# A change to a kernel

A Trainium2 kernel in raw Bass. Each change is traced through the code before it is run; then its result is given, and at the end why.

## The inputs

From the reference program:

~~~python
kernel_name = 'mk_audio_tower_d1_tok_aud1d768_r4_f2a7bf'
~~~

The reference program's inputs, by name, type and shape:

~~~text
x: float32 [16, 120000]
L0_tok_mel_filters: float32 [40, 51]
L0_tok_dct: float32 [13, 40]
L0_tok_w_proj: float32 [13, 192]
L0_tok_b_proj: float32 [192]
L0_attn_U_Q: float32 [96, 192]
L0_attn_V_Q: float32 [192, 96]
L0_attn_U_K: float32 [96, 192]
L0_attn_V_K: float32 [192, 96]
L0_attn_U_V: float32 [96, 192]
L0_attn_V_V: float32 [192, 96]
L0_attn_bias_q: float32 [192]
L0_attn_bias_k: float32 [192]
L0_attn_bias_v: float32 [192]
L0_attn_M_U: float32 [16, 64]
L0_attn_M_V: float32 [64, 16]
L0_ffn_gate_w: float32 [8, 192]
L0_ffn_gate_b: float32 [8]
L0_ffn_W1: float32 [8, 192, 192]
L0_ffn_B1: float32 [8, 192]
L0_ffn_W3: float32 [8, 192, 192]
L0_ffn_B3: float32 [8, 192]
L0_ffn_W2: float32 [8, 96, 192]
L0_ffn_B2: float32 [8, 192]
L0_ffn_Ws1: float32 [192, 192]
L0_ffn_Bs1: float32 [192]
L0_ffn_Ws3: float32 [192, 192]
L0_ffn_Bs3: float32 [192]
L0_ffn_Ws2: float32 [96, 192]
L0_ffn_Bs2: float32 [192]
~~~

## The kernel

This version passes the check below. Parts that the changes do not touch are left out, as marked.

~~~python
import concourse.bass as bass
from concourse import mybir
from contextlib import ExitStack
import itertools
B, T = 16, 120000
FRAME, STEP = 100, 160
NF = 1 + (T - FRAME) // STEP
BINS = FRAME // 2 + 1
NMEL, NMFCC = 40, 13
E, R, RM = 192, 96, 64
H, D = 12, 16
HG, G3 = 4, 3
TP, J = 125, 6
HC = 375
NX, I = 8, 96
NE1 = NX + 1
# ... lines 17 to 25 left out
MROWS = 2
HP = HG // 2
MSCALE = 32768.0
TILES = HG * J
LEAD = TILES + 8
NPAIR = B * G3 * TILES
PV_COLS = ((0, 188), (188, 375), (375, 563), (563, 750))
PV_FROM = HG + 1
# ... lines 34 to 43 stand in the diff
        tiles.append(("A", k) if k < a_tiles else ("M", k) if k == MT_AT and a_tiles > 15 else None)
        tiles.append(("B", k))
        if prep:
# ... lines 47 to 54 stand in the diff
    tiles += [("A", n - LEAD) for n in range(LEAD)] + [None]
    assert len(tiles) % 3 == 0
    return tiles
class Chain:
    def __init__(self, eng, sem, per):
        self.eng, self.sem, self.k, self.per, self.m = eng, sem, 0, per, 0
    def begin(self, m):
        self.m, self.k = m, 0
    def link(self, ins):
        self.k += 1
        ins.then_inc(self.sem, 1)
        self.eng.wait_ge(self.sem, self.per * self.m + self.k)
    def end(self):
        assert self.per == self.k, (self.per, self.k)
def build(nc, x, melT, dct, w_proj, b_proj, vqT, uqh, vkT, uk, vvT, uv, bqh, bk, bv, muT, mv, gwT, gb,
# ... lines 70 to 73 left out
    with ctx:
        def sb(name, shape, dt):
            return ctx.enter_context(nc.sbuf_tensor(name, shape, dt))
        def sem(name):
            return ctx.enter_context(nc.semaphore(name))
        h0_dram = nc.dram_tensor("h0_scratch", (B, TP, J * E), fp32, kind="Internal").ap()
        qk_dram = nc.dram_tensor("qk_scratch", (B, 2, 2, E, NF), fp16, kind="Internal").ap()
        v_dram = nc.dram_tensor("v_scratch", (B, TP, J * H * 32), fp32, kind="Internal").ap()
        idf = sb("idf", [128, 128], fp32)
        idh = sb("idh", [128, 128], fp16)
        big = sb("big", [128, 2 * HG * NF], fp32)
# ... lines 85 to 87 left out
        frT = big[0:FRAME, o_:o_ + NF]
        power = big[0:FRAME, o_ + NF:o_ + 2 * NF]
        logm = big[0:64, o_ + 2 * NF:o_ + 3 * NF]
# ... lines 91 to 96 left out
        qs = sb("qs", [128, G3, HP * NF], fp16)
        ks = sb("ks", [128, G3, HP * NF], fp16)
        parts = sb("parts", [128, 4, 2, NF], fp16)
        rest = sb("rest", [128, 2, NF], fp32)
        xA = sb("xA", [128, NF], fp32)
        xB = sb("xB", [128, NF], fp32)
        V = sb("V", [TP, G3, J, HG, 32], fp32)
        vtmp = sb("vtmp", [TP, J, H, 32], fp32)
        OT = sb("OT", [128, NF], fp32)
        x2Ah = sb("x2Ah", [128, NF], fp16)
        x2Al = sb("x2Al", [128, NF], fp16)
        x2B = sb("x2B", [128, NF], fp16)
# ... lines 109 to 112 left out
        gwh = sb("gwh", [128, 2, NX], fp16)
        gwl = sb("gwl", [128, 2, NX], fp16)
# ... lines 115 to 119 left out
        h1s = sb("h1s", [128, 2, 2, HC], fp32)
        hh = rest[:, 0, :].rearrange("p (n c) -> p n c", n=2)
        xg = sb("xg", [128, HC], fp32)
        xl = rest[:, 1, 0:HC]
        th = sb("th", [128, HC], fp32)
        ga = rest[:, 1, HC:NF]
        gt = sb("gt", [128, 2, HC], fp32)
        gg = sb("gg", [128, 3, HC], fp32)
# ... lines 128 to 133 stand in the diff
        wst0 = sb("wst0", [128, 2 * NFF], fp32)
        wst1 = sb("wst1", [128, 2 * NFF], fp32)
        dfts = sb("dfts", [FRAME, FRAME], fp32)
        melS = sb("melS", [FRAME, NMEL], fp32)
        wc = sb("wc", [64, E], fp32)
        lneps = sb("lneps", [128, 1], fp32)
        neghalf = sb("neghalf", [TP, J], fp32)
        idle = sb("idle", [1, 64], fp32)
# ... lines 142 to 154 left out
        lg = sb("lg", [TP, J, NX], fp32)
        sc = sb("sc", [TP, J, NX], fp32)
        sbia = sb("sbia", [TP, J, NX], fp32)
        rj = sb("rj", [TP, 4, J], fp32)
        r4 = sb("r4", [TP, 4, TILES], fp32)
        cmp1 = sb("cmp1", [TP, J, NX * NX], fp32)
        cmp2 = sb("cmp2", [TP, J, NX * NX], fp32)
        rank = sb("rank", [TP, J, NX], fp32)
# ... lines 163 to 167 left out
        gbb = sb("gbb", [TP, NX], fp32)
# ... lines 169 to 183 left out
        gstage = tmp(128, 2 * NX)
        assert o_ <= 4 * 2 * NF // 2
        ps = ctx.enter_context(nc.psum_tensor("ps", [128, 8, 512], fp32))
        def slot(s, rows=128, n=HC):
            return ps[0:rows, 2 * s:2 * s + 2, 0:n]
        tok_loaded, const_loaded, late_loaded = sem("tok_loaded"), sem("const_loaded"), sem("late_loaded")
        w_loaded, w_seen, w_split = [sem(f"w_loaded{i}") for i in range(2)], sem("w_seen"), sem("w_split")
        setup_dve, setup_pe, setup_copied, setup_pool = sem("setup_dve"), sem("setup_pe"), sem("setup_copied"), sem("setup_pool")
        setup_amax, scales_ready, ch_pool = sem("setup_amax"), sem("scales_ready"), sem("ch_pool")
        fr_loaded = [sem(f"fr_loaded{i}") for i in range(4)]
        fr_turned, frT_ready, dft_done, power_ready = sem("fr_turned"), sem("frT_ready"), sem("dft_done"), sem("power_ready")
        mel_done, log_ready, h0_done, h0_copied = sem("mel_done"), sem("log_ready"), sem("h0_done"), sem("h0_copied")
        h0_stored = [sem(f"h0_stored{i}") for i in range(2)]
        hp_loaded, ha_loaded = sem("hp_loaded"), sem("ha_loaded")
        var1_ready, ln1_ready, x_turned = sem("var1_ready"), sem("ln1_ready"), sem("x_turned")
        xA_ready, xB_ready, proj_done, part1_ready = sem("xA_ready"), sem("xB_ready"), sem("proj_done"), sem("part1_ready")
        parts_ready, qk_scaled = sem("parts_ready"), sem("qk_scaled")
        parts_stored, v_ready, v_stored = sem("parts_stored"), sem("v_ready"), sem("v_stored")
        v_loaded = [sem(f"v_loaded{g}") for g in range(G3)]
        stacks_loaded = [sem(f"stacks_loaded{g}") for g in range(G3)]
        maxrows_loaded = [sem(f"maxrows_loaded{g}") for g in range(G3)]
        a_done, max_done, b_done, exp_done, pv_done = sem("a_done"), sem("max_done"), sem("b_done"), sem("exp_done"), sem("pv_done")
        mparts_ready, max_turned, mT_ready = sem("mparts_ready"), sem("max_turned"), sem("mT_ready")
# ... lines 207 to 212 stand in the diff
        xg_ready, tanh_ready, g_ready, w2_done = sem("xg_ready"), sem("tanh_ready"), sem("g_ready"), sem("w2_done")
        y_added, y_stored = sem("y_added"), sem("y_stored")
        h_added, pow2_done, ch_route, ch_ln1, ch_dup = (sem(n) for n in ("h_added", "pow2_done", "ch_route", "ch_ln1", "ch_dup"))
        ch_setup, ch_pre, ch_att, ch_norm, ch_ffn, ch_ln2 = (sem(n) for n in ("ch_setup", "ch_pre", "ch_att", "ch_norm", "ch_ffn", "ch_ln2"))
        def wait(eng, s, value):
            if not isinstance(value, int) or value > 0:
                eng.wait_ge(s, value)
        MUL, ADD, SUB, MAX, MIN = ALU.mult, ALU.add, ALU.subtract, ALU.max, ALU.min
        tok_loads = [
            (idf[:], ident), (dfts[:], dft), (melS[0:BINS, :], melT), (melS[BINS:FRAME, :], melT[1:BINS - 1, :]),
# ... lines 223 to 228 left out
        late_loads = [
            (gstage[:, 0:NX], gwT[0:128, :]), (gstage[0:64, NX:2 * NX], gwT[128:E, :]), (gstage[64:128, NX:2 * NX], gwT[128:E, :]),
# ... lines 231 to 233 left out
            (t4[:], tri4.broadcast_to([TP, 16])), (t8[:], tri8.broadcast_to([TP, 64])), (gbb[:], gb.broadcast_to([TP, NX])),
        ]
        wloads = [(0, w1, 0), (0, w1, 1), (1, w3, 0), (1, w3, 1)] * 2
        def tile_read(tile, b, g):
            kind, k = tile[0], tile[1]
            if kind == "A":
                return max_done, 72 * b + 24 * g + k + LEAD + 1
            if kind == "B":
                return exp_done, 72 * b + 24 * g + k + 1
# ... lines 243 to 249 stand in the diff
            return (parts_ready, 4 * m + k - 1) if k < 6 else (v_ready, 3 * m + k - 5)
        PLAIN, FIRST = schedule(), first_schedule()
        SECTIONS = (schedule(prep=True), PLAIN, schedule(pre=2))
        LAST_A = 2 * TILES - LEAD
        def in_slot(tiles):
            return [(tile, p % 3) for p, tile in enumerate(tiles) if tile is not None]
        block = ctx.enter_context(nc.Block())
        @block.sync
        def _(sp):
            def load_frames(b, q):
                src = x[bass.ds(b, 1), :].rearrange("o (p j s) -> (o p) j s", p=TP, j=J)[:, :, 0:FRAME]
                sp.dma_start(frames[:, q], src).then_inc(fr_loaded[q], 16)
            def store_h0(b, q):
                sp.wait_ge(h0_copied, b + 1)
                dst = h0_dram[bass.ds(b, 1)].rearrange("o p e -> (o p) e")
                sp.dma_start(dst, h0t[:, q % 2, :]).then_inc(h0_stored[q % 2], 16)
            load_frames(0, 0)
            for dst, src in tok_loads[:3]:
                sp.dma_start(dst, src).then_inc(tok_loaded, 16)
            for q in range(1, 4):
                load_frames(q, q)
            for dst, src in late_loads:
                sp.dma_start(dst, src).then_inc(late_loaded, 16)
            for q in range(4):
                store_h0(q, q)
# ... lines 275 to 281 stand in the diff
            for q in range(4):
                store_h0(B - 4 + q, q)
            for q in range(2):
                sp.wait_ge(h0_stored[q], 16 * (B // 2))
            def h0_row(m):
                return h0_dram[bass.ds(m, 1)].rearrange("o p (j e) -> (o p) j e", j=J)
            def load_hP(m):
                wait(sp, x_turned, 2 * m)
                sp.dma_start(hP, h0_row(m)).then_inc(hp_loaded, 16)
            def load_hA(m):
                wait(sp, hA_free, m)
                wait(sp, ln2_ready, m)
                sp.dma_start(hA, h0_row(m)).then_inc(ha_loaded, 16)
            def store_parts(m):
                sp.wait_ge(parts_ready, 4 * (m + 1))
                for t in range(4):
# ... lines 298 to 300 left out
                    sp.dma_start(dst, parts[0:rows, t]).then_inc(parts_stored, 16)
            def store_v(m):
                sp.wait_ge(v_ready, 3 * (m + 1))
                dst = v_dram[bass.ds(m, 1)].rearrange("o p c -> (o p) c")
                sp.dma_start(dst, vtmp[:].rearrange("p j h c -> p (j h c)")).then_inc(v_stored, 16)
            def load_stacks(m, g):
                free_at = None if isinstance(m, int) and m == 0 else sp.snap(72 * m + 24 * g - 48)
                used_at = None if isinstance(m, int) and m == 0 else sp.snap(18 * m + 6 * g - 12)
                if g == 0:
                    sp.wait_ge(parts_stored, 64 * (m + 1))
                if free_at is not None:
                    sp.wait_ge(b_done, free_at)
                h0 = g * HG * D
                for i, (stack, order) in enumerate(((ks, KPARTS), (qs, QPARTS))):
                    for q in range(2):
                        for s, part in enumerate(order):
                            src = qk_dram[bass.ds(m, 1), 1 - i, part, h0:h0 + HG * D, :].rearrange("o (c r d) t -> (o r) d c t", r=2, d=D)[q]
                            dst = stack[64 * q + D * s:64 * q + D * s + D, g, :].rearrange("p (c t) -> p c t", c=HP)
                            sp.dma_start(dst, src).then_inc(stacks_loaded[g], 16)
                if g == 0:
                    sp.wait_ge(v_stored, 16 * (m + 1))
                if used_at is not None:
                    sp.wait_ge(pv_done, used_at)
                src = v_dram[bass.ds(m, 1)].rearrange("o p (j c) -> (o p) j c", j=J)[:, :, 128 * g:128 * g + 128]
                sp.dma_start(V[:, g].rearrange("p j h c -> p j (h c)"), src).then_inc(v_loaded[g], 16)
            def load_maxrows(m, g):
                sp.wait_ge(mT_ready, 3 * m + g + 1)
                for q in range(2):
                    for c in range(MROWS):
                        r0, n = TILES * c + HP * J * q, HP * J
                        dst = qs[64 * q + KROWS + c:64 * q + KROWS + c + 1, g, :].rearrange("o (r t) -> o r t", r=n)
                        sp.dma_start(dst, mTs[r0:r0 + n, :]).then_inc(maxrows_loaded[g], 16)
            def store_y(m):
                for n in range(2):
                    sp.wait_ge(y_added, 2 * m + n + 1)
                    dst = out[bass.ds(m, 1)].rearrange("o (p j) e -> (o p) j e", j=J)[:, 3 * n:3 * n + 3, :]
                    sp.dma_start(dst, hB[:, 3 * n:3 * n + 3, :]).then_inc(y_stored, 16)
# ... lines 338 to 359 left out
            store_parts(0)
            store_v(0)
            sp.wait_ge(setup_dve, 1)
            for g in range(G3):
                load_stacks(0, g)
            load_hP(2)
            load_maxrows(0, 0)
            store_parts(1)
# ... lines 368 to 374 stand in the diff
            body(B - 1, do_pre=False, nxt=False)
            store_y(B - 1)
            sp.wait_ge(y_stored, 32 * B)
        @block.gpsimd
        def _(pool):
            def load_w(n):
                _, w, rem = wloads[n]
# ... lines 382 to 394 left out
            nc.gpsimd.memset(cw[:, :, NX:NX + 1], 1.0).then_inc(setup_pool, 1)
# ... lines 396 to 412 left out
            def ffn_norm(m):
# ... lines 414 to 417 left out
                wait(pool, y_stored, 32 * m)
# ... lines 419 to 448 left out
            def route(m):
# ... lines 450 to 454 left out
                fold(rj[:, 1, :, None], sbia[:], NX)
                L(P_.tensor_tensor(rj[:, 2, :], rj[:, 1, :], negone[:], op=ALU.pow))
                L(P_.tensor_tensor(sc[:], sc[:], rj[:, 2, :, None].broadcast_to([TP, J, NX]), op=MUL))
                L(P_.tensor_tensor(sbia[:], sc[:], gbb[:, None, :].broadcast_to([TP, J, NX]), op=ADD))
# ... lines 459 to 467 left out
                ranks(sbia[:], NX, t8, rank[:])
                take_wait()
                L(P_.tensor_scalar(rank[:], rank[:], 2.0, None, ALU.is_lt))
                wait(pool, comb_turned, m)
                L(P_.tensor_tensor(cw[:, :, 0:NX], sc[:], rank[:], op=MUL))
# ... lines 473 to 501 left out
                    add_attention(b - 1, 2)
                    ffn_norm(b - 1)
                    route(b - 1)
                add_attention(b, 0)
                if do_pre:
                    pre_norm(b + 2)
                add_attention(b, 1)
# ... lines 509 to 515 stand in the diff
            add_attention(B - 1, 2)
            ffn_norm(B - 1)
            route(B - 1)
        @block.scalar
        def _(act):
            def halves(t):
                return t.rearrange("p (n c) -> p n c", n=2)
            for dst, src in tok_loads[3:]:
# ... lines 524 to 527 left out
            def square(b):
                act.wait_ge(dft_done, b + 1)
                if not isinstance(b, int):
                    act.wait_ge(mel_done, b)
                nc.scalar.activation(halves(power), slot(0, FRAME), ACT.Square).then_inc(power_ready, 1)
            def log(b):
                act.wait_ge(mel_done, b + 1)
                if not isinstance(b, int):
                    act.wait_ge(h0_done, b)
# ... lines 537 to 543 stand in the diff
                if i < 2:
                    act.wait_ge(x_turned, 2 * m + i + 1)
                    if i == 0:
                        wait(act, proj_done, 7 * m)
                        nc.scalar.activation(halves(xA[:]), slot(s), ACT.Copy).then_inc(xA_ready, 1)
                    else:
                        nc.scalar.activation(halves(xB[0:65, :]), slot(s, 65), ACT.Copy).then_inc(xB_ready, 1)
                elif i < 6:
# ... lines 552 to 554 left out
                    if t == 0:
                        wait(act, parts_stored, 64 * m)
                    nc.scalar.activation(halves(parts[0:rows, t, 0, :]), slot(s, rows), ACT.Copy).then_inc(part1_ready, 1)
                else:
                    q = i - 6
                    act.wait_ge(proj_done, 7 * m + q + 5)
                    if q == 0:
                        wait(act, v_stored, 16 * m)
                    src = ps[0:TP, 2 * s, 0:2 * E].rearrange("p (j h d) -> p j h d", j=2, h=H)
                    nc.scalar.activation(vtmp[:, 2 * q:2 * q + 2, :, 0:D], src, ACT.Copy).then_inc(v_ready, 1)
            def prep_tile(m, i, s):
                act.wait_ge(x2_turned, 2 * m + i + 1)
                raw, hi = ((xA, x2Ah), (xB, x2B))[i]
                if i == 0:
                    wait(act, h3_done, U * m)
# ... lines 570 to 575 stand in the diff
                for j in range(3 * step, 3 * step + 3):
                    ins = nc.scalar.activation(hn2[:, j, 0:E], hA[:, j, :], ACT.Identity, bias=nmr[:, j:j + 1], scale=rstd[:, 1, j:j + 1])
                if step == 1:
                    ins.then_inc(ch_dup, 1)
                    act.wait_ge(ch_dup, m + 1)
                    nc.scalar.activation(hn2[:, :, E:256], hn2[:, :, 128:E], ACT.Copy).then_inc(ln2_ready, 1)
            def gate_exp(m):
                act.wait_ge(logits_ready, m + 1)
                nc.scalar.activation(sc[:], lg[:], ACT.Exp).then_inc(gexp_ready, 1)
            def copy_outputs(b, g):
                act.wait_ge(pv_done, 18 * b + 6 * g + 6)
                wait(act, o_turned, 3 * b + g)
                nc.scalar.activation(halves(OT[:]), slot(3), ACT.Copy).then_inc(o_copied, 1)
            def att(b, g, tiles, before=None, hold=False):
                for tile, s in in_slot(tiles):
                    k = tile[1]
# ... lines 592 to 603 stand in the diff
                    act.wait_ge(b_done, 72 * b + 24 * g + k + 1)
                    wait(act, pv_done, 18 * b + 6 * g + i - 1)
                    nc.scalar.activation(probs[:, i % 2, 2 * c:2 * c + 2, HC * n:HC * n + HC], slot(s, TP), ACT.Exp,
                                         scale=wsc[0:TP, 21:22]).then_inc(exp_done, 1)
                    if k == 1 and before is not None:
                        copy_outputs(*before)
                if not hold:
                    copy_outputs(b, g)
            def ffn(m, outputs=None, turn_at=1):
                for u in range(U):
# ... lines 614 to 618 left out
                    for s in range(2):
                        ins = nc.scalar.activation(h1s[0:rows, u % 2, s, :], ps[0:rows, s, 0:HC], ACT.Identity,
# ... lines 621 to 624 left out
                    if u == turn_at:
                        act.wait_ge(comb_turned, m + 1)
                        wait(act, comb_spread, U * m)
                        nc.scalar.activation(halves(cTb[:]), slot(3, 4 * NE1), ACT.Copy)
                        wait(act, w2_done, U * m)
                        nc.scalar.activation(halves(cT[:]), slot(3, NE1), ACT.Copy).then_inc(combT_ready, 1)
# ... lines 631 to 633 left out
                first, last = isinstance(b, int) and b == 0, isinstance(b, int) and b == B - 1
                att(b, 0, sections[0], None if first else (b - 1, 2), hold=True)
                att(b, 1, sections[1], (b, 0), hold=not first)
                if not first:
                    ffn(b - 1, (b, 1))
                att(b, 2, sections[2], hold=not last)
            for tile, s in in_slot(FIRST):
                if tile[0] == "P":
# ... lines 642 to 648 stand in the diff
            for step in range(2):
# ... lines 650 to 655 stand in the diff
        def _(dve):
            V_ = nc.vector
            su = Chain(dve, ch_setup, 0)
            V_.memset(logm[32:64, :], 1.0)
            su.link(V_.memset(lneps[:], 1e-6))
            V_.memset(wmx[:], 0.0)
            V_.memset(mpart[:], 0.0)
            V_.memset(ks[:].rearrange("p g c -> p (g c)"), MSCALE)
            def setup_copy(n, dst, rows, cols, scale=1.0):
                dve.wait_ge(setup_pe, n)
                V_.tensor_scalar(dst, ps[0:rows, 7, 0:cols], scale, None, MUL).then_inc(setup_copied, 1)
# ... lines 667 to 670 left out
            V_.tensor_copy(idh[:], idf[:]).then_inc(setup_dve, 1)
# ... lines 672 to 686 left out
            def scales():
# ... lines 688 to 702 left out
                for half in range(2):
                    s_, h_, l_ = gstage[:, NX * half:NX * half + NX], gwh[:, half, :], gwl[:, half, :]
# ... lines 705 to 708 left out
            def copy_frames(b):
                dve.wait_ge(fr_turned, b + 1)
                wait(dve, dft_done, b)
                V_.tensor_copy(frT.rearrange("p (n c) -> p n c", n=2), slot(0, FRAME)).then_inc(frT_ready, 1)
            def copy_h0(b, q, stored):
# ... lines 714 to 716 left out
                V_.tensor_copy(h0t[:, q, :].rearrange("p (n c) -> p n c", n=3), ps[0:TP, 4:7, 0:2 * E]).then_inc(h0_copied, 1)
# ... lines 718 to 742 left out
            for b in range(6):
                copy_frames(b + 1)
                for n in range(3 * b + 1, min(3 * b + 4, len(setups))):
                    setup_copy(n + 1, *setups[n])
                copy_h0(b, b % 2, 16 * (b // 2) if b >= 2 else None)
                if b < 2:
                    largest(2 * b)
                    largest(2 * b + 1)
                if b == 2:
                    largest_all()
                if b == 3:
# ... lines 754 to 760 stand in the diff
            copy_frames(B - 1)
            for q in range(2):
                copy_h0(B - 2 + q, q, 16 * (B // 2 - 1))
            def pre_rest(m, t, s):
                rows = 128 if t % 2 == 0 else E - 128
                dve.wait_ge(part1_ready, 4 * m + t + 1)
                hi, lo = (parts[0:rows, t, c, :].rearrange("p (n c) -> p n c", n=2) for c in range(2))
                V_.tensor_tensor(lo, slot(s, rows), hi, op=SUB).then_inc(parts_ready, 1)
            def amax(a, s, n):
                dve.wait_ge(a_done, a + 1)
                V_.tensor_reduce(negp[:, 2 * n:2 * n + 2], slot(s, TP), axis=AX.X, op=MAX, negate=True).then_inc(max_done, 1)
            def max_parts(G):
                cha.begin(G)
                dve.wait_ge(max_done, 24 * G + 24)
                wait(dve, max_turned, G)
                halves = negp[:].rearrange("p (r h q) -> p r h q", h=2, q=2)
                cha.link(V_.tensor_tensor(negm[:].rearrange("p (q r) -> p r q", q=2), halves[:, :, 0, :], halves[:, :, 1, :], op=MIN))
# ... lines 778 to 780 left out
            def copy_mT(G, s, a, before):
# ... lines 782 to 786 left out
                V_.tensor_copy(mTs[:], ps[0:2 * TILES, 2 * s + 1, 384:384 + 63].bitcast(fp16)[:, 0:TP]).then_inc(mT_ready, 1)
            def norm(b, g, step):
                G = 3 * b + g
                o4 = ps[0:TP, 6:8, 0:128 * J // 2].rearrange("p n (q c) -> p n q c", q=TILES // 2)
                if step == 0:
# ... lines 792 to 794 left out
                    wait(dve, h_added, G)
# ... lines 796 to 810 left out
                    dve.wait_ge(ln1_ready, min(m + 3, B) if isinstance(m, int) else m + 3)
                    ln_var(chl, XS ** -2, var2_ready)
                    chl.end()
            def ffn_low(m, i):
                dve.wait_ge(x2hi_ready, 2 * m + i + 1)
                if i == 0:
                    V_.tensor_tensor(x2Al[:], xA[:], x2Ah[:], op=SUB).then_inc(x2lo_ready, 1)
                else:
# ... lines 819 to 825 stand in the diff
                chf.link(V_.tensor_reduce(rj[:, 0, :], lg[:], axis=AX.X, op=MAX))
                V_.tensor_tensor(lg[:], lg[:], rj[:, 0, :, None].broadcast_to([TP, J, NX]), op=SUB).then_inc(logits_ready, 1)
            def att(b, g, tiles, pre=False):
                before = None if (isinstance(b, int) and b == 0 and g == 0) else (b, g - 1) if g > 0 else (b - 1, 2)
                for tile, s in in_slot(tiles):
                    kind, k = tile[0], tile[1]
                    if k == MT_AT and kind in "AM":
                        copy_mT(3 * b + g + 1, s, 72 * b + 24 * g + k + LEAD if kind == "A" else None,
                                (maxrows_loaded[g], 64 * (b + 1)))
                    if kind == "A":
# ... lines 836 to 842 stand in the diff
                            norm(*before, 0)
                            norm(*before, 1)
                        if ("F", 0) in tiles:
                            if 5 <= k < 9:
                                ffn_norm(b - 1, k - 5)
                            if k in (15, 16):
                                ffn_low(b - 1, k - 15)
                        if pre and 6 <= k < 10:
                            pre_norm(b + 2, k - 6)
                        t = PRE_RESTS.get(k)
                        if ("P", 0, 2) in tiles and t is not None:
                            pre_rest(b + 2, t, dict(in_slot(tiles))[("P", t + 2, 2)])
            def swiglu(m, u):
# ... lines 856 to 859 left out
                for s in range(2):
                    ins = V_.scalar_tensor_tensor(hh[0:rows, s, :], ps[0:rows, 2 + s, 0:HC], fb[0:rows, 3, s * CH + c:s * CH + c + 1],
# ... lines 862 to 873 left out
            def weigh(m, u):
# ... lines 875 to 879 left out
                V_.tensor_tensor(gg[0:rows, u % 3, :], ps[0:rows, 4, 0:HC], gt[0:rows, u % 2, :], op=MUL).then_inc(g_ready, 1)
            def add_y(m, n):
# ... lines 882 to 884 left out
                V_.tensor_tensor(v, ps[0:TP, 5:8, 0:E], v, op=ADD).then_inc(y_added, 1)
# ... lines 886 to 903 left out
            for tile, s in in_slot(FIRST):
                kind, k = tile[0], tile[1]
                if kind == "A":
# ... lines 907 to 909 left out
                    amax(n, s, n % TILES)
                    if n == TILES - 1:
                        max_parts(0)
                if kind == "P" and 3 <= k < 7:
                    pre_rest(tile[2], k - 3, (s - 1) % 3)
                if kind == "P" and k == 2 and tile[2] == 0:
                    for step in range(4):
# ... lines 917 to 923 stand in the diff
            for step in range(2):
                norm(B - 1, 2, step)
            for step in range(4):
# ... lines 927 to 933 stand in the diff
            def mm(o, l, r, start=True, stop=True):
                return nc.tensor.matmul(o, l, r, start=start, stop=stop)
            def b7(rows, c0, c1):
                return ps[0:rows, 7, c0:c1]
            pe.wait_ge(tok_loaded, 16 * len(tok_loads))
            mm(b7(NMEL, 0, E), dct_s, wp_s).then_inc(setup_pe, 1)
            def setup_product(n):
# ... lines 941 to 943 left out
                if n == 2:
                    ins = mm(b7(D, 0, D), muT_s, mv_s)
                elif n == 3:
                    for h in range(H):
                        ins = mm(b7(R, D * h, D * h + D), uqh_s[:, R * h:R * h + R], mm_s)
                elif n == 4:
                    for h in range(H):
                        ins = mm(b7(1, D * h, D * h + D), bqh_s[:, h:h + 1], mm_s)
                else:
                    l, r_ = ((vqT_s, uq2), (vkT_s, uk_s), (vvT_s, uv_s))[(n - 5) // 2]
                    ins = mm(b7(128, 0, E), l[:, 0:128], r_) if n % 2 == 1 else mm(b7(64, 0, E), l[:, 128:E], r_)
                ins.then_inc(setup_pe, 1)
            pe.wait_ge(setup_dve, 1)
            def halves(s, rows, l, r):
                for q in range(2):
                    ins = mm(slot(s, rows)[:, q, :], l, r[:, HC * q:HC * q + HC])
                return ins
            def turn_frames(b, q, loaded):
# ... lines 962 to 964 left out
                for j in range(J):
                    ins = nc.tensor.transpose(ps[0:FRAME, j // 3, TP * (j % 3):TP * (j % 3) + TP], frames[:, q, j, :], idf[0:TP, 0:TP])
                ins.then_inc(fr_turned, 1)
            def transform(b):
                pe.wait_ge(frT_ready, b + 1)
                halves(0, FRAME, dfts[:], frT).then_inc(dft_done, 1)
            def energies(b):
# ... lines 972 to 974 left out
                halves(1, NMEL, melS[:], power).then_inc(mel_done, 1)
            def project(b):
# ... lines 977 to 979 left out
                for j in range(J):
                    ins = mm(ps[0:TP, 4 + j // 2, E * (j % 2):E * (j % 2) + E], logm[0:NMEL + 1, TP * j:TP * j + TP], wc[0:NMEL + 1, :])
# ... lines 982 to 987 left out
                if setup[1]:
                    setup_product(setup[1])
                transform(b + 1)
                if setup[2]:
                    setup_product(setup[2])
                project(b)
            turn_frames(0, 0, 16)
# ... lines 995 to 1001 stand in the diff
            project(B - 1)
            pe.wait_ge(h0_copied, B)
            pe.wait_ge(setup_copied, 10)
            pe.wait_ge(qk_scaled, 2)
            def turn(src, c0, cols, s):
                for j in range(J):
                    ins = nc.tensor.transpose(ps[0:cols, 2 * s + j // 3, TP * (j % 3):TP * (j % 3) + TP], src[:, j, c0:c0 + cols], idf[0:TP, 0:TP])
                return ins
            def pre_tile(m, i, s):
# ... lines 1011 to 1014 left out
                elif i < 6:
# ... lines 1016 to 1020 left out
                    for q in range(2):
                        mm(slot(s, rows)[:, q, :], w[:, 0, f0:f0 + rows], xA[:, HC * q:HC * q + HC], True, False)
                        ins = mm(slot(s, rows)[:, q, :], w[0:65, 1, f0:f0 + rows], xB[0:65, HC * q:HC * q + HC], False, True)
                    ins.then_inc(proj_done, 1)
                else:
                    for j in (2 * i - 12, 2 * i - 11):
                        o = ps[0:TP, 2 * s, E * (j % 2):E * (j % 2) + E]
                        mm(o, xA[:, TP * j:TP * j + TP], wv[:, 0, :], True, False)
                        ins = mm(o, xB[0:65, TP * j:TP * j + TP], wv[0:65, 1, :], False, True)
                    ins.then_inc(proj_done, 1)
            def prep_tile(m, i, s):
                if i < 2:
# ... lines 1033 to 1050 stand in the diff
                    r = slice(64 * q, 64 * q + KROWS)
                    ins = mm(slot(s, TP)[:, q, :], qs[r, g, NF * c + TP * j:NF * c + TP * j + TP],
                             ks[r, g, NF * c + HC * n2:NF * c + HC * n2 + HC])
                ins.then_inc(a_done, 1)
            def b_tile(g, k, s):
                i, n, c = k // HG, k % HG // HP, k % HP
                for q in range(2):
                    r = slice(64 * q, 64 * q + KROWS + MROWS)
                    ins = mm(slot(s, TP)[:, q, :], ks[r, g, NF * c + TP * i:NF * c + TP * i + TP],
                             qs[r, g, NF * c + HC * n:NF * c + HC * n + HC])
                ins.then_inc(b_done, 1)
            def turn_maxima(G, s):
                pe.wait_ge(mparts_ready, G + 1)
                nc.tensor.transpose(ps[0:3 * TILES, 2 * s + 1, 384:384 + 63].bitcast(fp16)[:, 0:TP],
                                    mpart[:].rearrange("p c r -> p (c r)"), idh[0:TP, 0:TP]).then_inc(max_turned, 1)
            def pv(b, g, i, part):
                if part == 0:
                    pe.wait_ge(exp_done, 72 * b + 24 * g + 4 * i + 4)
                    if i == 0:
                        wait(pe, norm_done, 3 * b + g)
                        pe.wait_ge(v_loaded[g], 16 * (b + 1))
                c0, c1 = PV_COLS[part]
                q = c0 // HC
                for h in range(HG):
                    ins = mm(ps[32 * h:32 * h + 32, 6 + q, c0 - HC * q:c1 - HC * q], V[:, g, i, h, :], probs[:, i % 2, h, c0:c1],
                             i == 0 and c0 % HC == 0, i == J - 1 and c1 % HC == 0)
                if part == len(PV_COLS) - 1:
                    ins.then_inc(pv_done, 1)
            def turn_outputs(G):
                pe.wait_ge(o_copied, G + 1)
                for j in range(J):
                    ins = nc.tensor.transpose(ps[0:TP, 6 + j // 3, 128 * (j % 3):128 * (j % 3) + 128], OT[:, TP * j:TP * j + TP], idf[:])
                ins.then_inc(o_turned, 1)
            def slot_read(tiles, p, b, g, before):
                while p >= 3:
                    p -= 3
                    if tiles[p] is not None:
                        return wait(pe, *tile_read(tiles[p], b, g))
                if before is not None:
                    tiles, b, g = before
                    return slot_read(tiles, len(tiles) + p, b, g, None)
# ... lines 1092 to 1094 left out
            def att(b, g, tiles, before, tail=None, pending=None, hold=False):
                first = isinstance(b, int) and b == 0 and g == 0
                for p, tile in enumerate(tiles):
                    if tile is None:
                        continue
                    kind, k, s = tile[0], tile[1], p % 3
                    slot_read(tiles, p, b, g, before)
                    if k == MT_AT and kind in "AM":
                        turn_maxima(3 * b + g + 1, s)
                    if kind == "A":
# ... lines 1105 to 1108 left out
                    if kind == "P":
                        pre_tile(b + tile[2], k, s)
                    if kind == "F":
                        prep_tile(b - 1, k, s)
                    if kind == "B":
# ... lines 1114 to 1118 left out
                    if pending is not None and kind in "AB" and k < 2:
                        if ("A", k) in tiles:
                            pv_parts(*pending, (PV_LAST[2 * k + (kind == "B")],))
                        elif kind == "B":
                            pv_parts(*pending, PV_LAST[2 * k:2 * k + 2])
                    if kind == ("A" if ("A", k) in tiles else "B") and k > PV_FROM:
# ... lines 1125 to 1127 left out
                    if tail is not None and k == 0 and kind in "AB":
                        if ("A", 0) not in tiles:
                            ffn_tail(tail, 0)
                        ffn_tail(tail, 0 if kind == "A" else 1)
# ... lines 1132 to 1134 left out
            def first_product(m, u, which, s):
                n, c = u // CH, u % CH
                rows = min(128, NFF - 128 * c)
                t = slice(HC * n, HC * n + HC)
                for q in range(2):
                    f = slice(NFF * q + 128 * c, NFF * q + 128 * c + rows)
                    o = slot(s, rows)[:, q, :]
                    mm(o, wAh[:, which, f], x2Ah[:, t], True, False)
                    mm(o, wAl[:, which, f], x2Ah[:, t], False, False)
                    mm(o, wAh[:, which, f], x2Al[:, t], False, False)
                    mm(o, wBh[:, which, f], x2B[:, t], False, False)
                    ins = mm(o, wBl[:, which, f], x2B[:, t], False, True)
                return ins
            def spread(m, u):
# ... lines 1149 to 1154 left out
                mm(ps[0:rows, 4, 0:HC], selb[:, 128 * c:128 * c + rows], cTb[:, HC * n:HC * n + HC]).then_inc(comb_spread, 1)
            def second_product(m, u):
                n, c = u // CH, u % CH
                rows = min(128, NFF - 128 * c)
                if c == 0:
                    if n == 1:
                        pe.wait_ge(y_added, 2 * m + 1)
                    for jj in range(3):
                        t = slice(HC * n + TP * jj, HC * n + TP * jj + TP)
                        mm(ps[0:TP, 5 + jj, 0:E], cT[:, t], b2s[:], True, False)
                pe.wait_ge(g_ready, U * m + u + 1)
                for jj in range(3):
                    ins = mm(ps[0:TP, 5 + jj, 0:E], gg[0:rows, u % 3, TP * jj:TP * jj + TP], w2s[0:rows, c, :], False, c == CH - 1)
                ins.then_inc(w2_done, 1)
            def ffn(m, before=None, turn_at=1):
                for u in range(U):
                    if u > 0:
                        pe.wait_ge(h1_copied, U * m + u)
                    elif before is not None:
# ... lines 1174 to 1179 left out
                    if u == turn_at:
                        pe.wait_ge(comb_ready, m + 1)
                        for j in range(J):
                            ins = nc.tensor.transpose(ps[0:72, 6 + j // 3, TP * (j % 3):TP * (j % 3) + TP], cw[:, j, :], idf[0:TP, 0:TP])
# ... lines 1184 to 1214 left out
            for p, tile in enumerate(FIRST):
# ... lines 1216 to 1218 left out
                if tile[0] == "P":
                    pre_tile(tile[2], tile[1], p % 3)
                else:
                    n = tile[1] + LEAD
                    if n % TILES == 0:
                        pe.wait_ge(stacks_loaded[n // TILES], 192)
                    if n == TILES + 2:
                        turn_maxima(0, p % 3)
# ... lines 1227 to 1233 stand in the diff
            pe.wait_ge(exp_done, NPAIR)
# ... lines 1235 to 1241 stand in the diff
ROUTE_OPS = 34
def kernel(**inputs):
    import numpy as np
    import concourse.bacc as bacc
    from concourse.bass_utils import run_bass_kernel_spmd
    def a(name):
        return np.asarray(inputs[name])
    def both(per_expert, shared):
        cols = []
        for s in range(2):
            p = per_expert[:, :, s::2]
            cols += [p.transpose(1, 0, 2).reshape(p.shape[1], NX * I), shared[:, s::2]]
# ... lines 1254 to 1269 left out
    arrays = dict(
# ... lines 1271 to 1277 left out
        w2=np.concatenate([a(f + "W2").reshape(NX * I, E), a(f + "Ws2")]), b2=np.concatenate([a(f + "B2"), a(f + "Bs2")[None]]),
# ... lines 1279 to 1283 left out
    for name, v in arrays.items():
        v = np.ascontiguousarray(v)
        fed["in_" + name] = v
        aps[name] = nc.dram_tensor("in_" + name, v.shape, mybir.dt.from_np(v.dtype), kind="ExternalInput").ap()
    aps["out"] = nc.dram_tensor("out", (B, NF, E), mybir.dt.float32, kind="ExternalOutput").ap()
    build(nc, **aps)
    return run_bass_kernel_spmd(nc, [fed], core_ids=[0]).results[0]["out"]
~~~

## The check

Each version is built for the chip and then run in the instruction-level simulator with its race detector on. The run must end, and the outputs must be finite and agree with the reference within bounds. A version can fail by a data race, a semaphore race, a deadlock, NaN or inf, wrong values, a read of memory that it has not written, or a refusal by the build. The simulator fills memory that was never written with NaN and refuses most reads of bytes that still belong to an earlier tile.

## Change 1, to the kernel above

~~~diff
--- before.py
+++ after.py
@@ -34,10 +34,10 @@
 PV_LAST = range(len(PV_COLS) * (J - 1), len(PV_COLS) * J)
 TURN_O = 3
 MT_AT = 18
-NPRE, NPREP = 9, 3
+NPRE, NPREP = 9, 4
 PRE_AFTER = {2: (0, 1), 6: (2,), 8: (3,), 10: (4,), 12: (5,), 14: (6,), 16: (7,), 19: (8,)}
 PRE_RESTS = {k + 1: tiles[0] - 2 for k, tiles in PRE_AFTER.items() if 2 <= tiles[0] < 6}
-PREP_AFTER = {14: (0, 1), 19: (2,)}
+PREP_AFTER = {14: (0, 1), 18: (2,), 20: (3,)}
 def schedule(prep=False, pre=None, a_tiles=TILES):
     tiles = []
     for k in range(TILES):
@@ -47,8 +47,7 @@
             tiles += [("F", i) for i in PREP_AFTER.get(k, ())]
         if pre is not None:
             tiles += [("P", i, pre) for i in PRE_AFTER.get(k, ())]
-    assert len(tiles) % 3 == 0
-    return tiles
+    return tiles + [None] * (-len(tiles) % 3)
 def first_schedule():
     tiles = [("P", i, 0) for i in range(NPRE)]
     tiles += [("P", i, 1) for i in range(NPRE)]
@@ -128,6 +127,7 @@
         selb = sb("selb", [4 * NE1, CH * 128], bf16)
         cTb = sb("cTb", [4 * NE1, NF], bf16)
         cT = sb("cT", [NE1, NF], fp32)
+        lT = sb("lT", [NX, NF], fp32)
         fb = sb("fb", [128, 6, 2 * CH], fp32)
         wmx = sb("wmx", [128, 12], fp32)
         wsc = sb("wsc", [128, 24], fp32)
@@ -207,6 +207,7 @@
         o_copied, o_turned, norm_done = sem("o_copied"), sem("o_turned"), sem("norm_done")
         var2_ready, rstd2_ready, ln2_ready, hA_free = sem("var2_ready"), sem("rstd2_ready"), sem("ln2_ready"), sem("hA_free")
         x2_turned, x2raw_ready, x2hi_ready, x2lo_ready = sem("x2_turned"), sem("x2raw_ready"), sem("x2hi_ready"), sem("x2lo_ready")
+        gate_copied, gate_turned = sem("gate_copied"), sem("gate_turned")
         gate_done, gate_read, logits_ready, gexp_ready, comb_ready = sem("gate_done"), sem("gate_read"), sem("logits_ready"), sem("gexp_ready"), sem("comb_ready")
         comb_turned, combT_ready, comb_spread = sem("comb_turned"), sem("combT_ready"), sem("comb_spread")
         h1_done, h3_done, h1_copied, hh_ready = sem("h1_done"), sem("h3_done"), sem("h1_copied"), sem("hh_ready")
@@ -243,7 +244,7 @@
             if kind == "M":
                 return mT_ready, 3 * b + g + 2
             if kind == "F":
-                return (x2raw_ready, 2 * (b - 1) + k + 1) if k < 2 else (gate_read, b)
+                return (x2raw_ready, 2 * (b - 1) + k + 1) if k < 2 else ((gate_copied, gate_read)[k - 2], b)
             m = b + tile[2]
             if k < 2:
                 return (xA_ready, xB_ready)[k], m + 1
@@ -275,7 +276,7 @@
                 load_frames(q + 4, q)
             sp.wait_ge(h0_stored[0], 16)
             sp.dma_start(hP, h0_dram[0].rearrange("p (j e) -> p j e", j=J)).then_inc(hp_loaded, 16)
-            with sp.Fori(1, B // 4 - 1) as i:
+            for i in range(1, B // 4 - 1):
                 for q in range(4):
                     store_h0(4 * i + q, q)
                     load_frames(4 * i + q + 4, q)
@@ -368,7 +369,7 @@
             store_v(1)
             body(0, do_ffn=False)
             body(1)
-            with sp.Fori(2, B - 3) as b:
+            for b in range(2, B - 3):
                 body(b)
             body(B - 3, more=False)
             body(B - 2, do_pre=False)
@@ -509,7 +510,7 @@
             pre_norm(1)
             body(0, do_ffn=False)
             body(1)
-            with pool.Fori(2, B - 2) as b:
+            for b in range(2, B - 2):
                 body(b)
             body(B - 2, do_pre=False)
             body(B - 1, do_pre=False)
@@ -537,7 +538,7 @@
                 nc.scalar.activation(halves(logm[0:NMEL, :]), slot(1, NMEL), ACT.Ln, bias=lneps[0:NMEL, :]).then_inc(log_ready, 1)
             square(0)
             log(0)
-            with act.Fori(1, B) as b:
+            for b in range(1, B):
                 square(b)
                 log(b)
             def pre_tile(m, i, s):
@@ -570,6 +571,10 @@
                 nc.scalar.activation(halves(raw[:]), slot(s), ACT.Copy).then_inc(x2raw_ready, 1)
                 act.wait_ge(x2raw_ready, 2 * m + i + 1)
                 nc.scalar.activation(hi[:], raw[:], ACT.Copy).then_inc(x2hi_ready, 1)
+            def copy_logits(m, s):
+                act.wait_ge(gate_done, m + 1)
+                wait(act, gate_turned, m)
+                nc.scalar.activation(halves(lT[:]), slot(s, NX), ACT.Copy).then_inc(gate_copied, 1)
             def ffn_apply(m, step):
                 if step == 0:
                     act.wait_ge(rstd2_ready, m + 1)
@@ -592,12 +597,14 @@
                     if ("F", 0) in tiles and tile[0] == "B":
                         if k in (11, 12):
                             ffn_apply(b - 1, k - 11)
-                        if k == 21:
+                        if k == 22:
                             gate_exp(b - 1)
                     if tile[0] == "P":
                         pre_tile(b + tile[2], k, s)
                     if tile[0] == "F" and k < 2:
                         prep_tile(b - 1, k, s)
+                    if tile[0] == "F" and k == 2:
+                        copy_logits(b - 1, s)
                     if tile[0] != "B":
                         continue
                     i, n, c = k // HG, k % HG // HP, k % HP
@@ -642,7 +649,7 @@
                     pre_tile(tile[2], tile[1], s)
             body(0, (PLAIN, PLAIN, SECTIONS[2]))
             body(1)
-            with act.Fori(2, B - 2) as b:
+            for b in range(2, B - 2):
                 body(b)
             body(B - 2, (SECTIONS[0], PLAIN, PLAIN))
             body(B - 1, (SECTIONS[0], schedule(a_tiles=LAST_A), schedule(a_tiles=0)))
@@ -650,6 +657,7 @@
                 ffn_apply(B - 1, step)
             for i in range(2):
                 prep_tile(B - 1, i, i)
+            copy_logits(B - 1, 2)
             gate_exp(B - 1)
             ffn(B - 1, turn_at=2)
         @block.vector
@@ -754,7 +762,7 @@
                     scales()
             for step in range(4):
                 pre_norm(0, step)
-            with dve.Fori(3, B // 2 - 1) as i:
+            for i in range(3, B // 2 - 1):
                 for q in range(2):
                     copy_frames(2 * i + q + 1)
                     copy_h0(2 * i + q, q, 16 * i)
@@ -819,7 +827,7 @@
                     V_.tensor_tensor(x2B[64:128, :], xB[64:128, :], x2B[64:128, :], op=SUB).then_inc(x2lo_ready, 1)
             def ffn_logits(m, s):
                 chf.begin(m)
-                dve.wait_ge(gate_done, m + 1)
+                dve.wait_ge(gate_turned, m + 1)
                 V_.tensor_scalar(lg[:], ps[0:TP, 2 * s, 0:J * NX].rearrange("p (j e) -> p j e", j=J), wsc[0:TP, 15:16], None,
                                  MUL).then_inc(gate_read, 1)
                 dve.wait_ge(gate_read, m + 1)
@@ -836,7 +844,7 @@
                         amax(72 * b + 24 * g + k + LEAD, s, (k + LEAD) % TILES)
                         if k == 15:
                             max_parts(3 * b + g + 1)
-                    if kind == "F" and k == 2:
+                    if kind == "F" and k == 3:
                         ffn_logits(b - 1, s)
                     if kind == "B":
                         if before is not None and k == 4:
@@ -917,7 +925,7 @@
                         pre_norm(1, step)
             body(0, (PLAIN, PLAIN, SECTIONS[2]))
             body(1)
-            with dve.Fori(2, B - 2) as b:
+            for b in range(2, B - 2):
                 body(b)
             body(B - 2, (SECTIONS[0], PLAIN, PLAIN))
             body(B - 1, (SECTIONS[0], schedule(a_tiles=LAST_A), schedule(a_tiles=0)))
@@ -927,7 +935,7 @@
                 ffn_norm(B - 1, step)
             ffn_low(B - 1, 0)
             ffn_low(B - 1, 1)
-            ffn_logits(B - 1, 2)
+            ffn_logits(B - 1, 0)
             ffn(B - 1)
         @block.tensor
         def _(pe):
@@ -995,7 +1003,7 @@
             transform(0)
             for b in range(3):
                 token_step(b, b + 1, 16, (3 * b + 2, 3 * b + 3, 3 * b + 4))
-            with pe.Fori(1, B // 4) as i:
+            for i in range(1, B // 4):
                 for q in range(4):
                     token_step(4 * i + q - 1, q, 16 * i + 16)
             energies(B - 1)
@@ -1033,18 +1041,23 @@
                     if i == 0:
                         pe.wait_ge(ln2_ready, m + 1)
                     turn(hn2, 128 * i, 128, s).then_inc(x2_turned, 1)
-                else:
+                elif i == 2:
                     pe.wait_ge(x2hi_ready, 2 * m + 2)
                     pe.wait_ge(x2lo_ready, 2 * m + 2)
+                    for q in range(2):
+                        t = slice(HC * q, HC * q + HC)
+                        o = slot(s, NX)[:, q, :]
+                        mm(o, gwh[:, 0, :], x2Ah[:, t], True, False)
+                        mm(o, gwl[:, 0, :], x2Ah[:, t], False, False)
+                        mm(o, gwh[:, 0, :], x2Al[:, t], False, False)
+                        mm(o, gwh[:, 1, :], x2B[:, t], False, False)
+                        ins = mm(o, gwl[:, 1, :], x2B[:, t], False, True)
+                    ins.then_inc(gate_done, 1)
+                else:
+                    pe.wait_ge(gate_copied, m + 1)
                     for j in range(J):
-                        c = slice(TP * j, TP * j + TP)
-                        o = ps[0:TP, 2 * s, NX * j:NX * j + NX]
-                        mm(o, x2Ah[:, c], gwh[:, 0, :], True, False)
-                        mm(o, x2Ah[:, c], gwl[:, 0, :], False, False)
-                        mm(o, x2Al[:, c], gwh[:, 0, :], False, False)
-                        mm(o, x2B[:, c], gwh[:, 1, :], False, False)
-                        ins = mm(o, x2B[:, c], gwl[:, 1, :], False, True)
-                    ins.then_inc(gate_done, 1)
+                        ins = nc.tensor.transpose(ps[0:TP, 2 * s, NX * j:NX * j + NX], lT[:, TP * j:TP * j + TP], idf[0:NX, 0:NX])
+                    ins.then_inc(gate_turned, 1)
             def a_tile(g, n, s):
                 c, j, n2 = n // (2 * J), n % (2 * J) // 2, n % 2
                 for q in range(2):
@@ -1227,7 +1240,7 @@
                     a_tile(n // TILES, n % TILES, p % 3)
             body(0, (PLAIN, PLAIN, SECTIONS[2]), (FIRST, 0, 0))
             body(1)
-            with pe.Fori(2, B - 2) as b:
+            for b in range(2, B - 2):
                 body(b)
             body(B - 2, (SECTIONS[0], PLAIN, PLAIN))
             body(B - 1, (SECTIONS[0], schedule(a_tiles=LAST_A), schedule(a_tiles=0)), (PLAIN, B - 2, 2))
@@ -1235,7 +1248,7 @@
             turn_outputs(3 * B - 1)
             pe.wait_ge(norm_done, 3 * B)
             for i in range(NPREP):
-                prep_tile(B - 1, i, i)
+                prep_tile(B - 1, i, i % 3)
             ffn(B - 1, turn_at=2)
             ffn_tail(B - 1, 0)
             ffn_tail(B - 1, 1)
~~~

### Trace

1. The diff, hunk by hunk.
 - NPREP becomes 4; PREP_AFTER puts F0 and F1 after k=14, F2 after 18, F3 after 20.
 - schedule() pads to a multiple of 3 instead of asserting.
 - New SBUF `lT` [8, 750] fp32; new semaphores `gate_copied`, `gate_turned`.
 - tile_read maps F2 to gate_copied and F3 to gate_read.
 - Every `Fori` becomes a Python `range` (sync, gpsimd, scalar, vector, tensor).
 - Scalar: new copy_logits; gate_exp moves from k=21 to 22; the epilogue calls copy_logits(B - 1, 2).
 - Vector: ffn_logits waits on gate_turned and runs at F3; the epilogue slot goes from 2 to 0.
 - Tensor: F2 computes [8, 750] logits with the gate weights stationary; F3 transposes them; the epilogue slot is `i % 3`.

2. Schedule lengths. With prep there are 48 A/B tiles and 4 F, so 52, padded to 54. Positions: A14 28, B14 29, F0 30, F1 31, A18 38, B18 39, F2 40 (slot 1), A19 41, B19 42, A20 43, B20 44, F3 45 (slot 0), A21 46, B21 47, A22 48, B23 51, None 52 and 53. PLAIN is 48 and the pre section 57. slot_read from the next section at p=1 looks at 55, 52 (None), then 49 = B22, which is the true last user of slot 1. in_slot enumerates before dropping None, so all engines agree on slots.

3. Slot reuse in the body. F2 at 40 waits on B17 at 37 (exp_done). F3 at 45 waits on B19 at 42. A20 at 43 reuses F2's slot and waits `gate_copied >= b`; copy_logits(b-1) makes the count exactly b. A22 at 48 reuses F3's slot and waits `gate_read >= b`, raised by ffn_logits(b-1). Both values match.

4. New operands. `o = slot(s, NX)[:, q, :]` is ps[0:8, 2s+q, 0:375], one bank per q, five products with start on the first and stop on the last. The terms are the old ones with operands swapped: gwh·x2Ah, gwl·x2Ah, gwh·x2Al, and both gate halves with x2B. Values match the old product transposed. lT is written in full, 8 by 750, before the F3 transposes read it under `pe.wait_ge(gate_copied, m + 1)`. The transposes put [125, 8] fp32 at columns 8j of bank 2s, which is the layout ffn_logits reads. The identity idf[0:8, 0:8] has the right size and dtype.

5. lT overwrite: copy_logits(m) waits `gate_turned, m`, raised by the last transpose of m-1. The Trainium skill's TensorE page states that matmuls start and complete in program order, so the last increment covers all six transposes.

6. Does the body deadlock? PE at F3 needs copy_logits at scalar position 40, after B18's exp; B18 (i=4) needs pv_done for three i's, and that exp is already demanded by slot_read at B19 (42). The vector engine reaches F3 after A20's amax. Scalar gate_exp at B22 (49) comes after F3 (45) in everyone's order. The exact PV placement lines are left out, but F3 itself adds no demand on a later tile. No cycle shows.

7. `Fori` to `range`: `if not isinstance(b, int): act.wait_ge(mel_done, b)` in square now never runs, and neither does the h0_done wait in log. Does that open power or logm? log(b-1) has already waited mel_done >= b before square(b), so power is covered. For logm, log(b) waits mel_done >= b+1, raised by energies(b). The pipeline order inside token_step is partly left out, but project(b) stands at its end and `energies(B - 1)` precedes `project(B - 1)`, so project(b-1) is issued before energies(b). Matmuls complete in order, so the dropped waits were redundant.

8. Other integer tests: `first` and `last` compare with 0 and B-1, which range(2, B-2) never reaches. `min(m + 3, B)` does not cap a middle trip at b-1 <= 12. `sp.snap` was already called with integer m from body(1). Trip counts match the Fori bounds.

9. Epilogue, PE: `prep_tile(B - 1, i, i % 3)` gives F0 slot 0, F1 slot 1, F2 slot 2, F3 slot 0. F3 writes bank 0, earlier read by scalar's prep_tile(B-1, 0, 0). That read finishes before copy_logits on scalar, because scalar waits on x2raw_ready itself, and F3 waits on gate_copied. So F3's own write is ordered.

10. What follows F3 in the epilogue? The next printed call is `ffn(B - 1, turn_at=2)`. At u=0 the branches are `if u > 0: pe.wait_ge(h1_copied, U * m + u)` and `elif before is not None:`; here u is 0 and before is None, so neither applies. first_product then writes slot(s), both banks of it. Scalar reads the h1 results from `ps[0:rows, s, 0:HC]` with s in 0 and 1, and swiglu reads `ps[0:rows, 2 + s, 0:HC]`, so the u=0 products fill banks 0 to 3.

11. Who still reads bank 0 then? The vector engine's `ffn_logits(B - 1, 0)`: after `dve.wait_ge(gate_turned, m + 1)` it reads ps[0:125, 0, 0:48]. That read can begin only when the last transpose completes, exactly when PE is free to start first_product into bank 0. gate_read, which marks the end of the read, is waited on by PE only through tile_read, and the epilogue makes no slot_read call. comb_ready, which would follow from gate_read, is waited on at `u == turn_at`, now u=2.

12. Could another wait cover it? first_product needs the split weights, x2Ah, x2Al and x2B; PE waited for x2hi and x2lo at F2, before F3. Lines 1174 to 1179 are left out, but nothing printed asks for gate_read there. With the former epilogue, the logits lay in bank 4; u=0 first products used banks 0 to 3, and those were covered by the x2hi/x2lo waits. Bank 4 is written by spread from cTb, made after comb_turned, so the old layout ordered itself. Slot 0 loses that protection.

13. Consequence: a TensorE write and a VectorE read of bank 0, overlapping partitions and columns 0 to 47, unordered. The PSUM page of the Trainium skill names such a pair on one bank × quadrant a collision. If the write lands first, the logits of the last batch are also wrong.

14. Weighing: the body traces clean, as do the new operands and the unrolled loops. The fault lies in the last batch's tail, where first_product(B-1, 0) into bank 0 is unordered with ffn_logits reading the same bank. The forecast is that the race detector reports a PSUM race there; wrong values would come only behind it. The remaining doubt is the unprinted lines in ffn.

Verdict before the run: it fails with a data race (chance of passing: 10 in 100).

### Result

The version failed with a data race.

~~~text
PsumBankConflict: PSUM bank conflict (core 0): DVE READ(ps) and the earlier PE WRITE(ps) both use PSUM bank 0, partitions 0-31, and nothing orders them: the earlier instruction is PE instruction #16149 and engine DVE is only synchronized with PE instructions through #16148.
Prior Instruction I-37274 :  PE Matmult out=[dt.float32@ps_set:[[4096, 128], [1, 375]]] in=[dt.float16@x2Ah_set:[[750, 128], [1, 375]], dt.float16@wAh_set:[[3456, 128], [1, 128]]] start_tensor_calc=True stop_tensor_calc=False tile_size=(128, 128) tile_position=(0, 0) 
Current Instruction I-16674 : DVE TensorScalarPtr wait:S[gate_turned]>=16 out=[dt.float32@lg_set:[[48, 125], [1, 48]]] in=[dt.float32@ps_set:[[4096, 125], [1, 48]], dt.float32@wsc_set+15:[[24, 125], [1, 1]]] op0=AluOpType.mult reverse0=False op1=AluOpType.bypass reverse1=False apply_transpose=False is_tensor_scalar_addr=False is_scalar_tensor_tensor=False is_tensor_tensor_scan=False negate_second_output=False  update:S[gate_read]++1
~~~

## Trying a fix

Steps 10 to 13 found it: PE Matmult #16149, the first product from `x2Ah`, meets DVE's `lg` read under `gate_turned>=16` in bank 0; #16148 is the last F3 transpose. PE needs `gate_read` at B before `ffn`; the body already has it at A22.

~~~diff
--- before.py
+++ after.py
@@ -1250,4 +1250,5 @@
             for i in range(NPREP):
                 prep_tile(B - 1, i, i % 3)
+            pe.wait_ge(gate_read, B)
             ffn(B - 1, turn_at=2)
             ffn_tail(B - 1, 0)
~~~

`ffn_logits` raises `gate_read` once per batch, 16 in all, on completion of the bank 0 read, so no product can enter the bank earlier. The read needs only `gate_turned`, which PE has already issued, so no cycle appears. The fifteen earlier batches ran without a report. The remaining risk is a later fault in the last feed-forward that the conflict hid, or output bounds not yet compared; it looks small. Chance of passing: 92 in 100.

The patched version passed the check.

The pass confirms that `gate_read` at B orders the tail's bank 0 read before the first product; it proves nothing beyond the simulator, as the patched version was not run on a chip. The patch cures the race. Putting F3 of the tail in slot 2, with `ffn_logits(B - 1, 2)`, is another place to mend, not run here.

## Why change 1 failed

The deciding rule is on the Trainium skill's PSUM page: two engines on one bank and quadrant need an order, because the chip does not arbitrate. It raises `PSUM_COLLISION`, and colliding reads mostly return wrong data. A chip is exposed whenever the two overlap (not run). Before the change, the tail's logits lay in slot 2, whose banks the u = 0 first products do not write.

The trace in hindsight. Steps 10 to 12 decided it: the slot, the reader's only wait, and no PE wait on `gate_read`. The message settles the doubt over the left-out lines in `ffn` that steps 12 and 14 named: nothing there ordered the pair.

Step 12's account of the old layout agrees with the printed lines: the spread writes `ps[0:rows, 4, 0:HC]` from `cTb`, scalar fills `cTb` after `comb_turned`, and PE makes those turns after `comb_ready`. Any wait of the spread for `cTb` is among the left-out lines 1149 to 1154.

Steps 6 and 7 rested partly on left-out lines: the PV placement and the order inside `token_step`. The patched version's pass shows no fault there in the simulator.

To carry over. When a PSUM result moves to another slot in code written apart from the loop, check which instruction of another engine next accesses that bank and quadrant, and whether anything orders it after the read: a wait for the reader's semaphore, or a chain of waits that follows from it. The loop's slot check does not run there.
